# A change to a kernel

A Trainium2 kernel in raw Bass. Each change is traced through the code before it is run; then its result is given, and at the end why.

## The inputs

From the reference program:

~~~python
kernel_name = 'mk_adaln_d2_jaxref_r8_e86b7f'
~~~

The reference program's inputs, by name, type and shape:

~~~text
L0_attn_x: float32 [8, 1024, 128]
L0_attn_Wq: float32 [512, 128]
L0_attn_Wk: float32 [512, 128]
L0_attn_Wv: float32 [1024, 128]
L0_ffn_w_q: float32 [128, 2048]
L0_ffn_bn_gamma: float32 [2048]
L0_ffn_bn_beta: float32 [2048]
L0_ffn_keys: float32 [8, 32, 2, 128]
L0_ffn_down_embed: float32 [1024, 128]
L0_ffn_up_embed: float32 [1024, 128]
L0_c: float32 [8, 128]
L0_wmod: float32 [128, 768]
L1_attn_W_qkva: float32 [384, 128]
L1_attn_gamma: float32 [128]
L1_ffn_W_r: float32 [128, 128]
L1_ffn_W_k: float32 [128, 128]
L1_ffn_W_v: float32 [128, 128]
L1_ffn_mu_r: float32 [128]
L1_ffn_mu_k: float32 [128]
L1_c: float32 [8, 128]
L1_wmod: float32 [128, 768]
~~~

## The kernel

This version passes the check below. Parts that the changes do not touch are left out, as marked.

~~~python
from contextlib import ExitStack
import concourse.bass as bass
from concourse import mybir
P = 128
B, N, D = 8, 1024, 128
TB = N // P
TT = B * TB
H, R = 8, 64
G = 16
NK, TOPK = 32, 8
LAG, DEEP = 5, 8
ROW_STEPS = (4, 5, 6, 7, 8, 9, 11, 12)
OUT_0, OUT_1, WEIGHTS, MAXIMA = 2, 9, 13, 14
LOW_LAG = 2
LN_EPS, BN_EPS, NORM_EPS = 1e-5, 1e-5, 1e-12
HALF = N // 2
# ... lines 17 to 42 left out
def build_attention(nc, x_dram, cT, wmod, w_qk, wv, xt, last_gate, ones, ident, ident_dram, half_neg, bank2, ring, obank, x_scratch, spare, wmod_sb, tile_sum, scales, table_loads):
    with ExitStack() as ctx:
        def sb(name, shape, dt=F32):
            return ctx.enter_context(nc.sbuf_tensor(name, shape, dt))
        def sem(name):
            return ctx.enter_context(nc.semaphore(name))
# ... lines 49 to 65 left out
        mean_var = sb("mean_var", [P, TB, 2])
        var = sb("var", [P, TB])
        rstd = sb("rstd", [P, TB])
# ... lines 69 to 227 left out
        def _(pool):
# ... lines 229 to 239 left out
            def root(n):
                pool.wait_ge(var_ready, n)
                nc.gpsimd.tensor_tensor(rstd[:], var[:], half_neg[:, 0:TB], ALU.pow).then_inc(rstd_ready, 1)
            def half_root(half):
                pool.wait_ge(var_ready, 2 * B + half)
                four = slice(4 * half, 4 * half + 4)
                nc.gpsimd.tensor_tensor(rstd[:, four], var[:, four], half_neg[:, 0:4], ALU.pow).then_inc(rstd_ready, 1)
# ... lines 247 to 300 left out
        def _(act):
            def wait_full(b, at):
                act.wait_ge(ring_full[bank_of(at)], filled(at))
            def turned_h(b, ahead):
                for k in range(2):
                    at = located(b, "t", ahead, k)
                    wait_full(b, at)
                    nc.scalar.activation(hT_f[:, k * HALF:(k + 1) * HALF], ring[bank_of(at)][:], ACT.Identity,
                                         bias=first_cols[:, 0, b + ahead:b + ahead + 1], scale=first_cols[:, 1, b + ahead:b + ahead + 1]).then_inc(hT_f_ready, 1)
            def q_and_k(b, h):
# ... lines 311 to 313 left out
                for k in range(2):
# ... lines 315 to 317 left out
                    bank = ring[bank_of(at)]
                    nc.scalar.activation(q_hh[s][0:R, cols], bank[0:R, :], ACT.Copy).then_inc(hi_ready, 1)
                    nc.scalar.activation(k_hl[s][0:R, cols], bank[R:P, :], ACT.Copy).then_inc(hi_ready, 1)
                    nc.scalar.activation(q_hh[s][R:P, cols], bank[0:R, :], ACT.Copy).then_inc(hi_ready, 1)
            def output_weights(b, h):
# ... lines 323 to 326 left out
                nc.scalar.activation(w_out[h % 2][:, 0:D], ring[bank_of(at)][:, 0:D], ACT.Copy).then_inc(w_ready, 1)
            def sums_out(b, h, half):
# ... lines 329 to 332 left out
                nc.scalar.activation(sums[half][:], obank[half][:], ACT.Copy).then_inc(sum_read, 1)
            def negated_max(b, h):
                for k in range(2):
                    at = located(b, "r", h, k)
                    wait_full(b, at)
                    nc.scalar.activation(q_lm[h % 2][R:R + 1, k * HALF:(k + 1) * HALF], ring[bank_of(at)][0:1, :], ACT.Copy, scale=-1.0).then_inc(neg_ready, 1)
# ... lines 339 to 366 left out
            nc.scalar.activation(silu[:, 0], c_sb[:], ACT.Exp, scale=-1.0).then_inc(exp_done, 1)
# ... lines 368 to 378 left out
        def _(dve):
            nc.vector.memset(half_neg[:], -0.5).then_inc(consts, 1)
# ... lines 381 to 390 left out
            def variance(link):
# ... lines 392 to 394 left out
                nc.vector.tensor_scalar(var[:], mean_var[:, :, 1], LN_EPS, None, ALU.add).then_inc(var_ready, 1)
# ... lines 396 to 440 left out
            def last_moments(link, half):
# ... lines 442 to 448 left out
                nc.vector.tensor_scalar(var[:, four], mean_var[:, four, 1], LN_EPS, None, ALU.add).then_inc(var_ready, 1)
# ... lines 450 to 488 left out
            def q_and_k(b, h):
# ... lines 490 to 492 left out
                for k in range(2):
                    cols = slice(k * HALF, (k + 1) * HALF)
                    bank = ring[bank_of(located(b, "p", h, k))]
                    dve.wait_ge(hi_ready, 6 * g + 3 * k + 3)
                    nc.vector.tensor_tensor(q_lm[s][0:R, cols], bank[0:R, :], q_hh[s][0:R, cols].bitcast(F32), ALU.subtract).then_inc(lo_ready, 1)
                    nc.vector.tensor_tensor(k_hl[s][R:P, cols], bank[R:P, :], k_hl[s][0:R, cols].bitcast(F32), ALU.subtract).then_inc(lo_ready, 1)
# ... lines 499 to 506 left out
            def row_maxima(b, h, i):
                if i == 0 and b * H + h:
                    dve.wait_ge(max_ready, b * H + h)
                for k in range(2):
                    at = located(b, "a", h, i, k)
                    wait_full(b, at)
                    nc.vector.tensor_reduce(maxes[:, i, k:k + 1], ring[bank_of(at)][:], AX.X, ALU.max).then_inc(rows_maxed, 1)
# ... lines 514 to 519 left out
            def gather_output(link, b, h, half):
                g, at = b * H + h, located(b, "o", h, half)
                one, t0 = ring[bank_of(at)], 4 * half
                three = obank[half][:, 0:3 * (D + 1)].rearrange("p (j d) -> p j d", j=3)
# ... lines 524 to 527 left out
                link(nc.vector.reciprocal(recip[:, t0 + 3:t0 + 4], one[:, D:D + 1]))
                if g:
                    dve.wait_ge(ring_o_read, 2 * (g - 1) + half + 2)
                add(t0 + 3, one[:, 0:D]).then_inc(ring_o_read, 1)
                dve.wait_ge(o_full, 2 * g + half + 1)
                link(nc.vector.reciprocal(recip[:, t0:t0 + 3], three[:, :, D]))
                if g:
                    dve.wait_ge(o_read, 6 * (g - 1) + 3 * half + 4)
                for j in range(3):
                    add(t0 + j, three[:, j, 0:D]).then_inc(o_read, 1)
# ... lines 538 to 605 left out
        def _(pe):
            def take(b, at):
# ... lines 608 to 610 left out
                return ring[bank_of(at)]
            def give(at, instruction):
                instruction.then_inc(ring_full[bank_of(at)], 1)
            def turn_h(b, ahead):
                for k in range(2):
                    pe.wait_ge(normed_ready, 2 * (b + ahead) + k + 1)
                    at = located(b, "t", ahead, k)
                    bank = take(b, at)
                    for i in range(4):
                        mm = nc.tensor.transpose(bank[:, i * P:(i + 1) * P], x1_next[:, 4 * k + i, :], ident[:])
                    give(at, mm)
            def q_and_k(b, h, batch):
                pe.wait_ge(hT_l_ready, 2 * batch + 2)
                for k in range(2):
                    at = located(b, "p", h, k)
                    bank, cols = take(b, at), slice(k * HALF, (k + 1) * HALF)
                    nc.tensor.matmul(bank[:], w_qk_l[:, h % H, :], hT_h[:, cols], start=True, stop=False)
                    nc.tensor.matmul(bank[:], w_qk_h[:, h % H, :], hT_l[:, cols], start=False, stop=False)
                    give(at, nc.tensor.matmul(bank[:], w_qk_h[:, h % H, :], hT_h[:, cols], start=False, stop=True))
            def weights_of(b, h):
                at = located(b, "w", h)
                bank = take(b, at)
# ... lines 633 to 635 left out
                give(at, nc.tensor.matmul(bank[:, 0:D], turn_now[:], wv_gated[:, h % H, :], start=True, stop=True))
            def score_rows(b, h, i):
# ... lines 638 to 640 left out
                for k in range(2):
                    at = located(b, "a", h, i, k)
                    bank = take(b, at)
                    give(at, nc.tensor.matmul(bank[:], q_hh[s][:, i * P:(i + 1) * P], k_hl[s][:, k * HALF:(k + 1) * HALF], start=True, stop=True))
            def turn_max(b, h):
                pe.wait_ge(max_ready, b * H + h + 1)
                for k in range(2):
                    at = located(b, "r", h, k)
                    bank = take(b, at)
                    for i in range(4):
                        mm = nc.tensor.matmul(bank[0:1, i * P:(i + 1) * P], row_max[:, 4 * k + i:4 * k + i + 1], ident_r[:], start=True, stop=True)
                    give(at, mm)
            def scores(b, h, s):
# ... lines 654 to 659 left out
                keys, queries = slice(i * P, (i + 1) * P), slice(half * HALF, (half + 1) * HALF)
                nc.tensor.matmul(st[s % 4], k_hl[w][:, keys], q_hh[w][:, queries], start=True, stop=False)
                nc.tensor.matmul(st[s % 4], k_h1[w][:, keys], q_lm[w][:, queries], start=False, stop=True).then_inc(st_full[s % 4], 1)
            def product(b, h, s):
# ... lines 664 to 670 left out
                nc.tensor.matmul(obank[half][:], x1_l[:, i, :], high, start=(i == 0), stop=False)
                nc.tensor.matmul(obank[half][:], x1_h[:, i, :], low, start=False, stop=False)
                nc.tensor.matmul(obank[half][:], x1_h[:, i, :], high, start=False, stop=(i == TB - 1)).then_inc(product_done, 1)
            def outputs(b, h, half):
                g = b * H + h
                at = located(b, "o", h, half)
                bank = take(b, at)
                pe.wait_ge(sum_read, 2 * g + half + 1)
                pe.wait_ge(w_ready, g + 2)
                for j in (3, 0, 1, 2):
                    out = bank[:, 0:D + 1] if j == 3 else obank[half][:, j * (D + 1):(j + 1) * (D + 1)]
# ... lines 682 to 705 left out
            def modulation():
# ... lines 707 to 711 left out
                for k in range(2):
                    mm = nc.tensor.matmul(bank2[0][0:B, k * HALF:k * HALF + 3 * D], silu[:, 1], wmod_sb[:, k * 3 * D:(k + 1) * 3 * D], start=True, stop=True)
# ... lines 714 to 732 left out
            nc.tensor.matmul(bank2[0][:, HALF:N], ones[:], bias_of.rearrange("p g k -> p (g k)"), start=True, stop=True)
# ... lines 734 to 740 left out
def build_product_key_table(nc, a, h2, ones, half_neg, banks, bank2, w_eff, sim_bias, three_ones, neg_mean, tile_sum, spare, wmod_sb, scales,
# ... lines 742 to 744 left out
    with ExitStack() as ctx:
        def sb(name, shape, dt=F32):
            return ctx.enter_context(nc.sbuf_tensor(name, shape, dt))
        def sem(name):
            return ctx.enter_context(nc.semaphore(name))
# ... lines 750 to 757 left out
        var = sb("pk_var", [P, 4, G])
# ... lines 759 to 775 left out
        bias, gram = bank2[0][:, 512:512 + G * NK], bank2[1][:, 0:D]
# ... lines 777 to 784 left out
        def _(act):
            nc.scalar.activation(bias_sb[:], bias[0:96], ACT.Copy).then_inc(bias_out, 1)
            nc.scalar.activation(sim_bias[:], bias[0:96], ACT.Copy).then_inc(bias_out, 1)
            act.wait_ge(sum_done, 2)
            nc.scalar.activation(neg_mean[:], banks[1][:, 0:1], ACT.Copy, scale=-1.0 / ntok).then_inc(mean_ready, 1)
# ... lines 790 to 796 left out
        def _(pool):
# ... lines 798 to 812 left out
            for k in range(2):
                groups = slice(HG * k, HG * k + HG)
                pool.wait_ge(var_ready, k + 1)
                nc.gpsimd.tensor_tensor(var[:, 2, groups], var[:, 1, groups], half_neg[:, 0:HG], ALU.pow).then_inc(rstd_ready, 1)
        @block.vector
        def _(dve):
# ... lines 819 to 826 left out
            for k in range(4):
                groups = slice(4 * k, 4 * k + 4)
# ... lines 829 to 831 left out
                link(nc.vector.tensor_reduce(var[:, 0, groups], prod[:], AX.X, ALU.add))
                if k % 2:
                    two = slice(4 * k - 4, 4 * k + 4)
                    nc.vector.tensor_scalar(var[:, 1, two], var[:, 0, two], BN_EPS, None, ALU.add).then_inc(var_ready, 1)
            for k in range(2):
                groups = slice(HG * k, HG * k + HG)
                dve.wait_ge(rstd_ready, k + 1)
                link(nc.vector.tensor_tensor(var[:, 3, groups], var[:, 2, groups], scales[:, 0, groups], ALU.mult))
                nc.vector.tensor_tensor(keys_s[:, groups], keysT[:, groups], spread(var[:, 3, groups], 2, NK), ALU.mult).then_inc(keys_ready, 1)
            for k in range(2):
                cols = slice(HG * NK * k, HG * NK * k + HG * NK)
# ... lines 843 to 868 left out
SHARE = 32
CODES = 3 * SHARE + 1
OWN = 64
# ... lines 872 to 877 left out
def build_experts(nc, x2, x_scratch, hc, ident, ones, banks, wide, w_eff, sim_bias, three_ones, neg_mean, low_iota, high_iota, early_iota, late_iota, downT, up, hot_rule, gate0, half_neg, later_loads, lead):
    with ExitStack() as ctx:
        def sb(name, shape, dt=F32):
            return ctx.enter_context(nc.sbuf_tensor(name, shape, dt))
        def sem(name):
            return ctx.enter_context(nc.semaphore(name))
# ... lines 884 to 911 left out
        c1, c1_dram, wmod1, wmod1_dram, mod_cols, shift_rows, scale_rows, spare_a, spare_b = lead
# ... lines 913 to 954 left out
        shares_ready = sem("ex_shares")
# ... lines 956 to 975 left out
        def _(sp):
            sp.dma_start(c1[:], c1_dram).then_inc(mod_in, 16)
            sp.dma_start(wmod1[:], wmod1_dram).then_inc(mod_in, 16)
            sp.dma_start(x2[:], x_scratch).then_inc(x_back, 16)
# ... lines 980 to 983 left out
        def _(act):
            def centred(u):
                act.wait_ge(turned_h, u + 1)
                nc.scalar.activation(hcT[:], h_bank[:, 0:2 * P], ACT.Identity, bias=neg_mean[:]).then_inc(hcT_ready, 1)
# ... lines 988 to 996 left out
            def float_ids(u):
# ... lines 998 to 1000 left out
                for dst, s, scale in ((x_part, 0, float(NK)), (y_part, 1, 1.0)):
                    nc.scalar.activation(dst[:], top_i[:, s].rearrange("p g k -> p k g"), ACT.Copy, scale=scale).then_inc(id_parts, 1)
# ... lines 1003 to 1005 left out
            def split_ids(u):
# ... lines 1007 to 1010 left out
                nc.scalar.activation(low_less[:], chosen_u[:, 1, :], ACT.Copy, bias=-127.0).then_inc(cast_done, 1)
            def coarse_shares(u):
                act.wait_ge(shares_ready, u + 1)
                nc.scalar.activation(to_turn[:, 2, :], shares[:], ACT.Copy, scale=W_SCALE).then_inc(coarse_share, 1)
# ... lines 1015 to 1020 left out
            def activations(u, k):
                act.wait_ge(g_full, 2 * u + k + 1)
                nc.scalar.activation(act_g[:, 4 * k:4 * k + 4, :], wide[k][:].rearrange("p (e t) -> p e t", e=4),
                                     ACT.Gelu_apprx_tanh).then_inc(g_ready, 1)
            def lows(u, begin, end):
                for j in range(begin, end):
# ... lines 1027 to 1030 left out
                    nc.scalar.activation(low_hot[:, first:first + 4, :], sim_bank[j % 2][:].rearrange("p (t m) -> p t m", t=4), ACT.Relu).then_inc(lows_read, 1)
# ... lines 1032 to 1039 left out
            def back(u):
                act.wait_ge(out_full, u + 1)
                nc.scalar.activation(x2[:, bass.ds(2 * u, 2), :], turn_bank[:, 0:256].rearrange("p (q d) -> p q d", q=2), ACT.Copy).then_inc(out_read, 1)
            def modulation_rows():
                for n in range(2):
                    act.wait_ge(mod_full, n + 1)
                    both = wide[n][:].rearrange("p (b j d) -> p b j d", b=4, j=2)
                    nc.scalar.activation(shift_rows[:, 4 * n:4 * n + 4, :], both[:, :, 0, :], ACT.Copy).then_inc(mod_read, 1)
                    nc.scalar.activation(scale_rows[:, 4 * n:4 * n + 4, :], both[:, :, 1, :], ACT.Copy, bias=ROOT_D, scale=ROOT_D).then_inc(mod_read, 1)
                act.wait_ge(mod_full, 3)
                nc.scalar.activation(mod_cols[:].rearrange("p j b -> p (j b)"), turn_bank[:, 0:4 * B], ACT.Copy).then_inc(mod_read, 1)
# ... lines 1051 to 1056 left out
            def means(u):
                act.wait_ge(out_read, u + 2)
                nc.scalar.sem_inc(turns, 1)
                for q in range(2):
                    row = x2[:, bass.ds(2 * u + q, 1), :].rearrange("p o d -> p (o d)")
                    last = nc.scalar.activation(scratch[:, 2 + q], row, ACT.Copy, scale=-1.0 / D, accum_out=neg_mu[:, q:q + 1])
                last.then_inc(neg_mu_ready, 1)
            def unit_rows(u):
                act.wait_ge(roots_ready, u + 2)
                nc.scalar.sem_inc(turns, 1)
                for q in range(2):
                    row = hc[:, bass.ds(2 * u + q, 1), :].rearrange("p o d -> p (o d)")
                    nc.scalar.activation(row, row, ACT.Copy, scale=roots[:, 2 + q:3 + q])
            def square_sums(u):
                act.wait_ge(neg_mu_ready, u + 1)
                nc.scalar.sem_inc(turns, 1)
                for q in range(2):
                    row = x2[:, bass.ds(2 * u + q, 1), :].rearrange("p o d -> p (o d)")
                    last = nc.scalar.activation(scratch[:, 4 + q], row, ACT.Square, bias=neg_mu[:, q:q + 1], accum_out=powers[:, q:q + 1])
                last.then_inc(powers_ready, 1)
            def unit_of(u):
# ... lines 1078 to 1094 left out
                back(u)
# ... lines 1096 to 1101 left out
            nc.scalar.activation(silu[:, 0], c1[:], ACT.Exp, scale=-1.0).then_inc(silu_steps, 1)
# ... lines 1103 to 1125 left out
            back(PAIRS - 2)
            lows(PAIRS - 1, SUMS_AT, BLOCKS)
            back(PAIRS - 1)
        @block.vector
        def _(dve):
            def front(u, base):
# ... lines 1132 to 1178 left out
                nc.vector.tensor_tensor(shares[:].rearrange("p (q k h) -> p q h k", q=2, k=TOPK), expd[:].rearrange("p (q h) k -> p q h k", q=2),
                                        spread(tot[:, 1, :].rearrange("p (q h) -> p q h", q=2), 3, TOPK), ALU.mult).then_inc(shares_ready, 1)
# ... lines 1181 to 1204 left out
            def weigh(u):
                dve.wait_ge(g_ready, 2 * u + 2)
                for k in range(2):
                    tok = slice(64 * k, 64 * k + 64)
                    dve.wait_ge(w_full, 4 * u + 2 * k + 2)
                    for q in range(2):
                        w = wide[q][:, 512 * k:512 * k + 512].rearrange("p (t e) -> p e t", e=8)
# ... lines 1212 to 1230 left out
        def _(pe):
# ... lines 1232 to 1245 left out
            def low_square(u, j):
# ... lines 1247 to 1251 left out
                elif not (isinstance(u, int) and u == 0):
# ... lines 1253 to 1257 left out
            def activations(u):
# ... lines 1259 to 1261 left out
                for e in range(8):
                    mm = nc.tensor.matmul(wide[e // 4][:, e % 4 * 2 * P:(e % 4 + 1) * 2 * P], downT[:, e * P:(e + 1) * P], hT[:], start=True, stop=True)
# ... lines 1264 to 1269 left out
            def modulation():
                pe.wait_ge(silu_steps, 5)
                for b in range(B):
                    mm = nc.tensor.matmul(wide[b // 4][:, b % 4 * 2 * D:(b % 4 + 1) * 2 * D], silu_rows[:, b], wmod1[:, 0:2 * D], start=True, stop=True)
# ... lines 1274 to 1278 left out
            def turn(u):
                pe.wait_ge(weights_ready, u + 1)
                pe.wait_ge(cast_done, 2 * u + 1)
                if not (isinstance(u, int) and u == 0):
                    pe.wait_ge(out_read, u)
                if isinstance(u, int) and u == 0:
                    pe.wait_ge(ident_ready, 1)
                for s in range(4):
                    mm = nc.tensor.matmul(turn_bank[:, s * P:(s + 1) * P], to_turn[:, s, :], ident_h[:], start=True, stop=True)
                mm.then_inc(turned, 1)
            def expert_weights(u):
                pe.wait_ge(hots_ready, 2 * u + 2)
                pe.wait_ge(g_ready, 2 * u + 2)
                for t in range(P):
# ... lines 1293 to 1296 left out
                    for part in range(2):
                        for q in range(2):
                            rows = slice(64 * q, 64 * q + 64)
                            mm = nc.tensor.matmul(wide[q][:, 8 * t:8 * t + 8], low_hot[rows, t, :], value_hot[rows, t, part, :],
# ... lines 1301 to 1303 left out
            def combine(u):
# ... lines 1305 to 1311 left out
                for q in range(2):
                    nc.tensor.matmul(turn_bank[:, q * D:(q + 1) * D], ident[:], x2[:, 2 * u + q, :], start=True, stop=False)
# ... lines 1314 to 1325 left out
            turn(0)
# ... lines 1327 to 1330 left out
            with pe.Fori(0, PAIRS - 2) as u:
# ... lines 1332 to 1335 left out
                turn(u + 1)
# ... lines 1337 to 1340 left out
            turn(PAIRS - 1)
# ... lines 1342 to 1346 left out
        def _(pool):
# ... lines 1348 to 1380 left out
            def rows_of_codes(u):
                pool.wait_ge(cast_done, 2 * u + 2)
                for part in range(PARTS):
# ... lines 1384 to 1386 left out
                    some = slice(OWN + SHARE * part, OWN + SHARE * part + SHARE)
                    nc.gpsimd.tensor_tensor(codes[0:SHARE, part, :], to_turn[some, 0, :], low_less[some, :], ALU.mult).then_inc(code_ready, 1)
                    pool.wait_ge(code_ready, 2 * PARTS * u + 2 * part + 1)
                    nc.gpsimd.sem_inc(turns, 1)
                    nc.gpsimd.tensor_copy(codes[SHARE:2 * SHARE, part, :], to_turn[some, 0, :]).then_inc(code_ready, 1)
                    pool.wait_ge(code_ready, 2 * PARTS * u + 2 * part + 2)
            def second_roots(n):
# ... lines 1394 to 1399 left out
                nc.gpsimd.tensor_tensor(roots[:], floored[:], half_neg[:, 0:4], ALU.pow).then_inc(roots_ready, 1)
            def modulated(u, b):
                pool.wait_ge(roots_ready, u + 1)
                nc.gpsimd.sem_inc(turns, 1)
                nc.gpsimd.tensor_tensor(scratch[:, 6:8], x2[:, bass.ds(2 * u, 2), :], spread(neg_mu[:], 2, D), ALU.add).then_inc(scaled_ready, 1)
# ... lines 1405 to 1407 left out
                scale, shift = [spread(t[:, bass.ds(b, 1), :].rearrange("p o d -> p (o d)"), 1, 2) for t in (scale_rows, shift_rows)]
                pool.wait_ge(scaled_ready, 3 * u + 2)
                nc.gpsimd.sem_inc(turns, 1)
                nc.gpsimd.tensor_tensor(scratch[:, 6:8], scratch[:, 6:8], scale, ALU.mult).then_inc(scaled_ready, 1)
# ... lines 1412 to 1416 left out
            nc.gpsimd.memset(floors[:, 0:2], D * LN_EPS).then_inc(codes_made, 1)
# ... lines 1418 to 1430 left out
            def batch_of_units(b):
                for i in range(4):
# ... lines 1433 to 1441 left out
                    elif not (isinstance(b, int) and i == 0):
# ... lines 1443 to 1462 left out
def build_second_layer(nc, x2, units, w_qkva, w_rkv, cols, mod_cols, shift_rows, scale_rows, ident, half_neg, ring, obank, wide, out):
    with ExitStack() as ctx:
        def sb(name, shape, dt=F32):
            return ctx.enter_context(nc.sbuf_tensor(name, shape, dt))
        def sem(name):
            return ctx.enter_context(nc.semaphore(name))
# ... lines 1469 to 1471 left out
        now_cols = sb("l1_now_cols", [P, 2, 2, B])
        prev_cols = sb("l1_prev_cols", [P, 2, 2, B])
        moments = sb("l1_moments", [P, 2, TB, 6])
        mean_var = sb("l1_mean_var", [P, 2, TB, 2])
        var = sb("l1_var", [P, 2, TB])
        rstd = sb("l1_rstd", [P, 2, TB])
# ... lines 1478 to 1482 left out
        mixed = sb("l1_mixed", [P, TB, D])
# ... lines 1484 to 1487 left out
        mix_now = sb("mix_now", [P, 2, N])
        mix_prev = sb("mix_prev", [P, 2, N + 1])
        rgate = sb("rgate", [P, N])
        kact = sb("kact", [P, N])
# ... lines 1492 to 1500 left out
        y_ready = sem("l1_y")
        y_back = sem("l1_y_back")
        x_scanned = sem("l1_x_scanned")
        var2_ready = sem("l1_var2")
        rstd2_ready = sem("l1_rstd2")
        mixed_ready = sem("l1_mixed_ready")
        mix_turned = sem("l1_mix_turned")
        shares_ready = sem("l1_mix_shares")
        xk_ready = sem("l1_xk")
        xr_ready = sem("l1_xr")
        k_full = sem("l1_k_full")
        r_full = sem("l1_r_full")
        relu_ready = sem("l1_relu")
        rgate_ready = sem("l1_rgate")
        kact_ready = sem("l1_kact")
        v_full = sem("l1_v_full")
        rv_ready = sem("l1_rv")
        rv_back = sem("l1_rv_back")
        x_ready = sem("l1_x")
        stored = sem("stored")
        block = ctx.enter_context(nc.Block())
        def half(k):
            return slice(k * HALF, (k + 1) * HALF)
        def some(b, k):
            return slice(b * TB + 4 * k, b * TB + 4 * k + 4)
        gate_a, mix_shift, mix_scale, gate_b = range(4)
        of_r, of_k, of_v = range(3)
        def gate(j, b):
            return mod_cols[:, j, b:b + 1]
        @block.sync
        def _(sp):
            for b in range(B):
                for k in range(2):
                    sp.wait_ge(x_ready, 2 * b + k + 1)
                    sp.dma_start(out[:, some(b, k), :], x2[:, some(b, k), :]).then_inc(stored, 16)
            sp.wait_ge(stored, 32 * B)
# ... lines 1537 to 1557 stand in the diff
        def _(act):
            def last_normed(k):
                act.wait_ge(last_steps, 3)
                for t in range(4 * k, 4 * k + 4):
                    made = nc.scalar.activation(h[:, t], x2[:, (B - 1) * TB + t], ACT.Identity, bias=shift[:, t:t + 1], scale=rstd[:, 0, t:t + 1])
                made.then_inc(last_steps, 1)
            def last_squares(k):
                act.wait_ge(last_steps, 7)
                for t in range(4 * k, 4 * k + 4):
                    made = nc.scalar.activation(units[:, (B - 1) * TB + t], h[:, t], ACT.Square, accum_out=squares[:, t:t + 1])
                made.then_inc(last_steps, 1)
            def last_units(k):
                act.wait_ge(last_steps, 11)
                for t in range(4 * k, 4 * k + 4):
                    made = nc.scalar.activation(units[:, (B - 1) * TB + t], h[:, t], ACT.Copy, scale=r_norm[:, t:t + 1])
                made.then_inc(last_steps, 1)
            def turned_units(b, k):
                act.wait_ge(turned, 2 * b + k + 1)
                nc.scalar.activation(xnT[:, half(k)], ring[k][:], ACT.Copy, scale=gamma_s[:]).then_inc(xnT_ready, 1)
            def decays(b, k):
                act.wait_ge(a_full, 2 * b + k + 1)
                nc.scalar.activation(decay[:, half(k)], ring[k][:], ACT.Sigmoid).then_inc(decay_ready, 1)
            def shares(b, k, j):
                if j == of_k:
                    act.wait_ge(mix_turned, 2 * b + k + 1)
                nc.scalar.activation(mix_now[:, j, half(k)], obank[k][:], ACT.Identity,
# ... lines 1584 to 1599 stand in the diff
                if scanning:
                    turned_units(b + 1, 0)
                    decays(b + 1, 0)
# ... lines 1603 to 1608 stand in the diff
                    decays(b + 1, 1)
                if back:
# ... lines 1611 to 1623 stand in the diff
            def moments_of(which, b, t0, t1):
# ... lines 1625 to 1635 stand in the diff
            def last_modulated(k):
                four = h[:, 4 * k:4 * k + 4]
                dve.wait_ge(last_steps, 5)
                link(nc.vector.scalar_tensor_tensor(four, spread(scale_rows[:, B - 1], 1, 4), 1.0 / ROOT_D, four, ALU.mult, ALU.mult))
                nc.vector.tensor_tensor(four, four, spread(shift_rows[:, B - 1], 1, 4), ALU.add).then_inc(last_steps, 1)
            def last_floor():
                dve.wait_ge(last_steps, 9)
                nc.vector.tensor_scalar(floored[:], squares[:], NORM_EPS * NORM_EPS, None, ALU.max).then_inc(last_steps, 1)
            def scan(b, k):
                dve.wait_ge(decay_ready, 2 * b + k + 1)
                dve.wait_ge(kv_full, 2 * b + k + 1)
                link(nc.vector.tensor_tensor_scan(scanned[:, half(k)], decay[:, half(k)], wide[1][:, half(k)], 0.0 if k == 0 else scanned[:, HALF - 1:HALF], ALU.mult, ALU.add))
            def gated_scan(b, k):
                dve.wait_ge(q_full, 2 * b + k + 1)
                nc.vector.scalar_tensor_tensor(y[:, half(k)], scanned[:, half(k)], gate(gate_a, b), wide[0][:, half(k)], ALU.mult, ALU.mult).then_inc(y_ready, 1)
            def add_scanned(b, k):
                dve.wait_ge(y_back, 2 * b + k + 1)
                nc.vector.tensor_tensor(x2[:, some(b, k)], x2[:, some(b, k)], ring[k][:].rearrange("p (t d) -> p t d", t=4), ALU.add).then_inc(x_scanned, 1)
# ... lines 1654 to 1675 stand in the diff
                link(nc.vector.tensor_scalar(gate_tmp[:, 0], gates, 0.0, 2.0, ALU.is_ge, ALU.mult))
                link(nc.vector.scalar_tensor_tensor(gate_tmp[:, 1], gates, -1.0, gates, ALU.mult, ALU.max))
                link(nc.vector.tensor_scalar(gate_tmp[:, 1], gate_tmp[:, 1], 0.25, None, ALU.max))
                link(nc.vector.scalar_tensor_tensor(gates, gate_tmp[:, 0], -1.0, gate_tmp[:, 1], ALU.add, ALU.mult))
                link(nc.vector.tensor_scalar(mu_rest[:], cols[:, 1:3], -1.0, 1.0, ALU.mult, ALU.add))
                nc.vector.memset(mix_prev[:, :, 0:1], 0.0)
                for j in (of_r, of_k):
                    nc.vector.tensor_scalar(now_cols[:, j], mod_cols[:, mix_shift:mix_scale + 1], cols[:, 1 + j:2 + j], None, ALU.mult)
                    last = nc.vector.tensor_scalar(prev_cols[:, j], mod_cols[:, mix_shift:mix_scale + 1], mu_rest[:, j:j + 1], None, ALU.mult)
                last.then_inc(consts_ready, 1)
            nc.vector.tensor_scalar(gamma_s[:], cols[:, 0:1], ROOT_D, None, ALU.mult).then_inc(consts_ready, 1)
# ... lines 1687 to 1695 stand in the diff
                if back:
                    mix_normed(b, 0)
# ... lines 1698 to 1723 stand in the diff
                for i in range(4):
                    mm = nc.tensor.transpose(bank[:, i * P:(i + 1) * P], src(i), ident[:])
                return mm
            def turn_units(b, k):
                if b == B - 1 and k == 0:
                    pe.wait_ge(last_steps, 13)
                if b:
                    pe.wait_ge(x_scanned, 2 * b - 1 + k)
                turn(ring[k], lambda i: units[:, b * TB + 4 * k + i]).then_inc(turned, 1)
            def qkva_product(j, bank, full):
                def product(b, k):
                    pe.wait_ge(xnT_ready, 2 * b + k + 1)
                    if b and j < 2:
                        pe.wait_ge(y_ready, 2 * b - 1 + k)
                    nc.tensor.matmul(bank(k), w_qkva[:, j * D:(j + 1) * D], xnT[:, half(k)], start=True, stop=True).then_inc(full, 1)
                return product
            a_product = qkva_product(2, lambda k: ring[k][:], a_full)
            kv_product = qkva_product(1, lambda k: wide[1][:, half(k)], kv_full)
            q_product = qkva_product(0, lambda k: wide[0][:, half(k)], q_full)
            def turn_y(b, k):
                pe.wait_ge(y_ready, 2 * b + k + 1)
                pe.wait_ge(decay_ready, 2 * b + k + 1)
# ... lines 1746 to 1811 stand in the diff
            return ctx.enter_context(nc.sbuf_tensor(name, shape, dt))
        bank2 = [ctx.enter_context(nc.psum_tensor(f"bank2_{i}", [P, N], F32)) for i in range(2)]
        ring = [ctx.enter_context(nc.psum_tensor(f"ring{i}", [P, 512], F32)) for i in range(2)]
        obank = [ctx.enter_context(nc.psum_tensor(f"obank{i}", [P, 512], F32)) for i in range(2)]
        xt = sb("xt", [P, TT, D])
        gate0 = sb("gate0", [P, B, D])
        ident = sb("ident_sb", [P, P])
        ones = sb("ones", [P, P])
        half_neg = sb("half_neg", [P, TT])
        w_eff = sb("w_eff", [P, G * NK])
        sim_bias = sb("sim_bias", [96, G * NK], BF16)
        three_ones = sb("three_ones", [96, P], BF16)
        neg_mean = sb("neg_mean", [P, 1])
# ... lines 1825 to 1831 left out
        banks = ring + obank
        build_attention(nc, args["x"], args["c0"], args["wmod0"], args["w_qk"], args["wv"], xt, gate0, ones, ident, args["ident"], half_neg,
                        bank2, ring, obank, out, spare, wmod_sb, tile_sum, scales, table_loads)
        x2 = sb("x2", [P, TT, D])
# ... lines 1836 to 1838 left out
        w_rkv = sb("w_rkv", [P, 3, D])
        cols = sb("cols", [P, 3])
        mod_cols = sb("l1_mod_cols", [P, 4, B])
        shift_rows, scale_rows = spare[0], spare[1]
        later_loads = [(w_qkva, args["w_qkva"]), (w_rkv, args["w_rkv"]), (cols, args["cols"])]
        lead = (c1, args["c1"], wmod1, args["wmod1"], mod_cols, shift_rows, scale_rows, spare[2], spare[3])
        with ExitStack() as experts:
            def ex(name, shape, dt=F32):
                return experts.enter_context(nc.sbuf_tensor(name, shape, dt))
# ... lines 1848 to 1855 left out
            build_product_key_table(nc, args, xt, ones, half_neg, banks, bank2, w_eff, sim_bias, three_ones, neg_mean, tile_sum, spare, wmod_sb, scales,
                                    loads, count, low_iota, high_iota, early_iota, late_iota)
            build_experts(nc, x2, out, xt, ident, ones, banks, bank2, w_eff, sim_bias, three_ones, neg_mean, low_iota, high_iota, early_iota, late_iota, downT, up, hot_rule,
                          gate0, half_neg, later_loads, lead)
        build_second_layer(nc, x2, xt, w_qkva, w_rkv, cols, mod_cols, shift_rows, scale_rows, ident, half_neg, ring, obank, bank2, out)
# ... lines 1861 to 1868 left out
def kernel(**inputs):
# ... lines 1870 to 1874 left out
    lay = {
# ... lines 1876 to 1883 left out
        "w_rkv": np.stack([a["L1_ffn_W_r"].T, a["L1_ffn_W_k"].T, a["L1_ffn_W_v"].T], axis=1),
# ... lines 1885 to 1906 left out
~~~

## The check

Each version is built for the chip and then run in the instruction-level simulator with its race detector on. The run must end, and the outputs must be finite and agree with the reference within bounds. A version can fail by a data race, a semaphore race, a deadlock, NaN or inf, wrong values, a read of memory that it has not written, or a refusal by the build. The simulator fills memory that was never written with NaN and refuses most reads of bytes that still belong to an earlier tile.

## Change 1, to the kernel above

~~~diff
--- before.py
+++ after.py
@@ -1537,21 +1537,23 @@
         @block.gpsimd
         def _(pool):
             def second_rstd(b):
-                pool.wait_ge(var2_ready, b + 1)
-                nc.gpsimd.tensor_tensor(rstd[:, 1], var[:, 1], half_neg[:, 0:TB], ALU.pow).then_inc(rstd2_ready, 1)
+                for k in range(2 if b == B - 1 else 1):
+                    some = slice(4 * k, 4 * k + 4) if b == B - 1 else slice(0, TB)
+                    pool.wait_ge(var2_ready, b + k + 1)
+                    nc.gpsimd.tensor_tensor(rstd[:, 1, some], var[:, 1, some], half_neg[:, some], ALU.pow).then_inc(rstd2_ready, 1)
             def mix(b, k, j, shares, ready):
                 pool.wait_ge(shares_ready, 8 * b + 4 * k + shares)
                 nc.gpsimd.tensor_tensor(mix_now[:, j, half(k)], mix_now[:, j, half(k)], mix_prev[:, j, half(k)], ALU.add).then_inc(ready, 1)
             pool.wait_ge(last_steps, 1)
             nc.gpsimd.tensor_tensor(rstd[:, 0], var[:, 0], half_neg[:, 0:TB], ALU.pow).then_inc(last_steps, 1)
             for b in range(-1, B):
-                if b >= 0:
+                if 0 <= b < B - 1:
                     for k in range(2):
                         mix(b, k, of_k, 2, xk_ready)
                         mix(b, k, of_r, 4, xr_ready)
                 if b + 1 < B:
                     second_rstd(b + 1)
-                if b == 4:
+                if b == 3:
                     pool.wait_ge(last_steps, 10)
                     nc.gpsimd.tensor_tensor(r_norm[:], floored[:], half_neg[:, 0:TB], ALU.pow).then_inc(last_steps, 1)
         @block.scalar
@@ -1584,16 +1586,23 @@
                                      bias=now_cols[:, j, 0, b:b + 1], scale=now_cols[:, j, 1, b:b + 1]).then_inc(shares_ready, 1)
                 nc.scalar.activation(mix_prev[:, j, 1 + k * HALF:1 + (k + 1) * HALF], obank[k][:], ACT.Identity,
                                      bias=prev_cols[:, j, 0, b:b + 1], scale=prev_cols[:, j, 1, b:b + 1]).then_inc(shares_ready, 1)
+            def last_shares(k, j):
+                b = B - 1
+                if j == of_k:
+                    act.wait_ge(mix_turned, 2 * b + k + 1)
+                nc.scalar.activation(mix_prev[:, j, 1 + k * HALF:1 + (k + 1) * HALF], ring[k][:], ACT.Identity,
+                                     bias=mod_cols[:, mix_shift, b:b + 1], scale=prev_cols[:, j, 1, b:b + 1]).then_inc(shares_ready, 1)
             def gates(b, k):
+                k_bank, r_bank = (w[:, half(k)] for w in wide) if b == B - 1 else (o[:] for o in obank)
                 act.wait_ge(k_full, 2 * b + k + 1)
-                nc.scalar.activation(kact[:, half(k)], obank[0][:], ACT.Relu).then_inc(relu_ready, 1)
+                nc.scalar.activation(kact[:, half(k)], k_bank, ACT.Relu).then_inc(relu_ready, 1)
                 act.wait_ge(relu_ready, 2 * b + k + 1)
                 nc.scalar.activation(kact[:, half(k)], kact[:, half(k)], ACT.Square).then_inc(kact_ready, 1)
                 act.wait_ge(r_full, 2 * b + k + 1)
-                nc.scalar.activation(rgate[:, half(k)], obank[1][:], ACT.Sigmoid).then_inc(rgate_ready, 1)
+                nc.scalar.activation(rgate[:, half(k)], r_bank, ACT.Sigmoid).then_inc(rgate_ready, 1)
             act.wait_ge(consts_ready, 1)
             for b in range(-1, B + 1):
-                scanning, back, mixing = b + 1 < B, 0 <= b < B, b > 0
+                scanning, back, mixing = b + 1 < B, 0 <= b < B - 1, b > 0
                 if mixing:
                     gates(b - 1, 0)
                     gates(b - 1, 1)
@@ -1603,6 +1612,10 @@
                     turned_units(b + 1, 1)
                 if b == 0:
                     act.wait_ge(consts_ready, 2)
+                if b in (2, 3):
+                    last_squares(b - 2)
+                if b in (4, 5):
+                    last_units(b - 4)
                 if back:
                     shares(b, 0, of_k)
                 if scanning:
@@ -1611,13 +1624,13 @@
                     shares(b, 0, of_r)
                     shares(b, 1, of_k)
                     shares(b, 1, of_r)
-                if b in (-1, 0):
-                    last_normed(b + 1)
-                if b in (3, 4):
-                    last_squares(b - 3)
-                if b == 5:
-                    last_units(0)
-                    last_units(1)
+                if b == -1:
+                    last_normed(0)
+                    last_normed(1)
+                if b == B - 1:
+                    for k in range(2):
+                        last_shares(k, of_k)
+                        last_shares(k, of_r)
         @block.vector
         def _(dve):
             link = Chain(dve, steps, 0)
@@ -1625,11 +1638,11 @@
                 for t in range(t0, t1):
                     last = nc.vector.bn_stats(moments[:, which, t], x2[:, b * TB + t])
                 return last
-            def variance_of(which, ready):
-                for t in range(TB):
+            def variance_of(which, ready, t0=0, t1=TB):
+                for t in range(t0, t1):
                     last = nc.vector.bn_aggr(mean_var[:, which, t], moments[:, which, t])
                 link(last)
-                nc.vector.tensor_scalar(var[:, which], mean_var[:, which, :, 1], LN_EPS, None, ALU.add).then_inc(ready, 1)
+                nc.vector.tensor_scalar(var[:, which, t0:t1], mean_var[:, which, t0:t1, 1], LN_EPS, None, ALU.add).then_inc(ready, 1)
             def last_shift():
                 dve.wait_ge(last_steps, 2)
                 nc.vector.scalar_tensor_tensor(shift[:], mean_var[:, 0, :, 0], -1.0, rstd[:, 0], ALU.mult, ALU.mult).then_inc(last_steps, 1)
@@ -1654,22 +1667,33 @@
             def second_moments(b, k):
                 dve.wait_ge(x_scanned, 2 * b + k + 1)
                 last = moments_of(1, b, 4 * k, 4 * k + 4)
-                if k:
+                if k or b == B - 1:
                     link(last)
             def mix_normed(b, k):
-                if k == 0:
-                    dve.wait_ge(rstd2_ready, b + 1)
+                if k == 0 or b == B - 1:
+                    dve.wait_ge(rstd2_ready, b + k + 1)
                 if b:
                     dve.wait_ge(mix_turned, 2 * b - 1 + k)
                 for t in range(4 * k, 4 * k + 4):
                     made = nc.vector.tensor_scalar(mixed[:, t], x2[:, b * TB + t], mean_var[:, 1, t, 0:1], rstd[:, 1, t:t + 1], ALU.subtract, ALU.mult)
                 made.then_inc(mixed_ready, 1)
             def gated(b, k):
+                if b == B - 1:
+                    dve.wait_ge(rgate_ready, 2 * b + k + 1)
                 dve.wait_ge(v_full, 2 * b + k + 1)
                 nc.vector.scalar_tensor_tensor(rgate[:, half(k)], rgate[:, half(k)], gate(gate_b, b), obank[k][:], ALU.mult, ALU.mult).then_inc(rv_ready, 1)
             def add_mixed(b, k):
+                bank = (ring if b == B - 1 else obank)[k]
                 dve.wait_ge(rv_back, 2 * b + k + 1)
-                nc.vector.tensor_tensor(x2[:, some(b, k)], x2[:, some(b, k)], obank[k][:].rearrange("p (t d) -> p t d", t=4), ALU.add).then_inc(x_ready, 1)
+                nc.vector.tensor_tensor(x2[:, some(b, k)], x2[:, some(b, k)], bank[:].rearrange("p (t d) -> p t d", t=4), ALU.add).then_inc(x_ready, 1)
+            def last_bias():
+                dve.wait_ge(xk_ready, 2 * B - 2)
+                dve.wait_ge(xr_ready, 2 * B - 2)
+                link(nc.vector.tensor_copy(mix_prev[:, :, 0:1], now_cols[:, :, 0, B - 1:B]))
+            def last_mix(k, j, ready):
+                b = B - 1
+                dve.wait_ge(shares_ready, 8 * b + 2 * k + 2)
+                nc.vector.scalar_tensor_tensor(mix_now[:, j, half(k)], ring[k][:], now_cols[:, j, 1, b:b + 1], mix_prev[:, j, half(k)], ALU.mult, ALU.add).then_inc(ready, 1)
             def mixing_cols():
                 link(nc.vector.tensor_scalar(mod_cols[:, mix_scale], mod_cols[:, mix_scale], 1.0, None, ALU.add))
                 gates = mod_cols[:, 0:4:3]
@@ -1687,9 +1711,9 @@
             mixing_cols()
             link(moments_of(0, B - 1, 0, TB))
             variance_of(0, last_steps)
-            for b in range(-1, B + 1):
-                scanning, back, mixing = b + 1 < B, 0 <= b < B, b > 0
-                if b == 5:
+            for b in range(-1, B - 1):
+                back, mixing = b >= 0, b > 0
+                if b == 4:
                     last_floor()
                 if mixing:
                     gated(b - 1, 0)
@@ -1698,26 +1722,40 @@
                 if mixing:
                     gated(b - 1, 1)
                     add_mixed(b - 1, 0)
-                if scanning:
-                    scan(b + 1, 0)
+                scan(b + 1, 0)
                 if back:
                     mix_normed(b, 1)
-                if scanning:
-                    gated_scan(b + 1, 0)
+                gated_scan(b + 1, 0)
                 if mixing:
                     add_mixed(b - 1, 1)
-                if scanning:
-                    scan(b + 1, 1)
-                    add_scanned(b + 1, 0)
-                    gated_scan(b + 1, 1)
-                    second_moments(b + 1, 0)
-                    add_scanned(b + 1, 1)
-                    second_moments(b + 1, 1)
-                    variance_of(1, var2_ready)
+                scan(b + 1, 1)
                 if b == -1:
                     last_shift()
-                if b in (1, 2):
-                    last_modulated(b - 1)
+                add_scanned(b + 1, 0)
+                gated_scan(b + 1, 1)
+                second_moments(b + 1, 0)
+                if b + 1 == B - 1:
+                    variance_of(1, var2_ready, 0, 4)
+                add_scanned(b + 1, 1)
+                second_moments(b + 1, 1)
+                variance_of(1, var2_ready, 4 if b + 1 == B - 1 else 0)
+                if b in (0, 1):
+                    last_modulated(b)
+            last_bias()
+            mix_normed(B - 1, 0)
+            gated(B - 2, 0)
+            mix_normed(B - 1, 1)
+            last_mix(0, of_k, xk_ready)
+            gated(B - 2, 1)
+            last_mix(0, of_r, xr_ready)
+            last_mix(1, of_k, xk_ready)
+            add_mixed(B - 2, 0)
+            last_mix(1, of_r, xr_ready)
+            add_mixed(B - 2, 1)
+            gated(B - 1, 0)
+            gated(B - 1, 1)
+            add_mixed(B - 1, 0)
+            add_mixed(B - 1, 1)
         @block.tensor
         def _(pe):
             def turn(bank, src):
@@ -1746,66 +1784,86 @@
                 turn(ring[k], lambda i: y[:, (4 * k + i) * P:(4 * k + i + 1) * P]).then_inc(y_back, 1)
             def turn_mixed(b, k):
                 pe.wait_ge(mixed_ready, 2 * b + k + 1)
-                if b:
+                if 0 < b < B - 1:
                     pe.wait_ge(x_ready, 2 * b - 1 + k)
-                turn(obank[k], lambda i: mixed[:, 4 * k + i]).then_inc(mix_turned, 1)
+                turn((ring if b == B - 1 else obank)[k], lambda i: mixed[:, 4 * k + i]).then_inc(mix_turned, 1)
             def k_product(b, k):
                 pe.wait_ge(xk_ready, 2 * b + k + 1)
-                if k:
+                if b == B - 1:
+                    pe.wait_ge(y_ready, 2 * B)
+                elif k:
                     pe.wait_ge(relu_ready, 2 * b + 1)
                 else:
                     pe.wait_ge(shares_ready, 8 * b + 4)
-                nc.tensor.matmul(obank[0][:], w_rkv[:, of_k], mix_now[:, of_k, half(k)], start=True, stop=True).then_inc(k_full, 1)
+                nc.tensor.matmul(wide[0][:, half(k)] if b == B - 1 else obank[0][:], w_rkv[:, of_k], mix_now[:, of_k, half(k)], start=True, stop=True).then_inc(k_full, 1)
             def r_product(b, k):
                 pe.wait_ge(xr_ready, 2 * b + k + 1)
-                if k:
+                if b == B - 1:
+                    pe.wait_ge(y_ready, 2 * B)
+                elif k:
                     pe.wait_ge(rgate_ready, 2 * b + 1)
                 else:
                     pe.wait_ge(shares_ready, 8 * b + 8)
-                nc.tensor.matmul(obank[1][:], w_rkv[:, of_r], mix_now[:, of_r, half(k)], start=True, stop=True).then_inc(r_full, 1)
+                nc.tensor.matmul(wide[1][:, half(k)] if b == B - 1 else obank[1][:], w_rkv[:, of_r], mix_now[:, of_r, half(k)], start=True, stop=True).then_inc(r_full, 1)
             def v_product(b, k):
-                pe.wait_ge(relu_ready if k == 0 else rgate_ready, 2 * b + 2)
+                if b == B - 1:
+                    pe.wait_ge(x_ready, 2 * b - 1 + k)
+                else:
+                    pe.wait_ge(relu_ready if k == 0 else rgate_ready, 2 * b + 2)
                 pe.wait_ge(kact_ready, 2 * b + k + 1)
                 nc.tensor.matmul(obank[k][:], w_rkv[:, of_v], kact[:, half(k)], start=True, stop=True).then_inc(v_full, 1)
             def turn_rv(b, k):
                 pe.wait_ge(rv_ready, 2 * b + k + 1)
-                turn(obank[k], lambda i: rgate[:, (4 * k + i) * P:(4 * k + i + 1) * P]).then_inc(rv_back, 1)
-            for b in range(-1, B + 1):
-                scanning, back, mixing = b + 1 < B, 0 <= b < B, b > 0
+                turn((ring if b == B - 1 else obank)[k], lambda i: rgate[:, (4 * k + i) * P:(4 * k + i + 1) * P]).then_inc(rv_back, 1)
+            for b in range(-1, B - 1):
+                back, mixing = b >= 0, b > 0
                 if mixing:
                     k_product(b - 1, 0)
-                if scanning:
-                    turn_units(b + 1, 0)
+                turn_units(b + 1, 0)
                 if back:
                     turn_y(b, 1)
                 if mixing:
                     r_product(b - 1, 0)
                     k_product(b - 1, 1)
                     r_product(b - 1, 1)
-                if scanning:
-                    turn_units(b + 1, 1)
+                turn_units(b + 1, 1)
                 if mixing:
                     v_product(b - 1, 0)
                     v_product(b - 1, 1)
-                if scanning:
-                    a_product(b + 1, 0)
+                a_product(b + 1, 0)
                 if mixing:
                     turn_rv(b - 1, 0)
-                if scanning:
-                    kv_product(b + 1, 0)
-                    q_product(b + 1, 0)
+                kv_product(b + 1, 0)
+                q_product(b + 1, 0)
                 if back:
                     turn_mixed(b, 0)
                 if mixing:
                     turn_rv(b - 1, 1)
-                if scanning:
-                    a_product(b + 1, 1)
-                    kv_product(b + 1, 1)
+                a_product(b + 1, 1)
+                kv_product(b + 1, 1)
                 if back:
                     turn_mixed(b, 1)
-                if scanning:
-                    turn_y(b + 1, 0)
-                    q_product(b + 1, 1)
+                turn_y(b + 1, 0)
+                q_product(b + 1, 1)
+            k_product(B - 2, 0)
+            turn_y(B - 1, 1)
+            r_product(B - 2, 0)
+            k_product(B - 2, 1)
+            r_product(B - 2, 1)
+            v_product(B - 2, 0)
+            turn_mixed(B - 1, 0)
+            v_product(B - 2, 1)
+            turn_rv(B - 2, 0)
+            turn_mixed(B - 1, 1)
+            k_product(B - 1, 0)
+            turn_rv(B - 2, 1)
+            r_product(B - 1, 0)
+            k_product(B - 1, 1)
+            r_product(B - 1, 1)
+            v_product(B - 1, 0)
+            v_product(B - 1, 1)
+            turn_rv(B - 1, 0)
+            turn_rv(B - 1, 1)
 def build(nc, args, out):
     with ExitStack() as ctx:
         def sb(name, shape, dt=F32):
~~~

### Trace

1. The diff by hunk, with B=8 and TB=8.
 - Pool: `second_rstd(7)` becomes two halves; `mix` stops at b=6; the `r_norm` step moves to b==3.
 - ACT: new `last_shares` reads `ring[k]` and writes `mix_prev`; `gates(7)` reads `wide`; `last_squares` moves to b=2,3, `last_units` to 4,5, `last_normed` to -1.
 - DVE: half-range `variance_of`; changed waits in `mix_normed` and `gated`; `add_mixed(7)` reads `ring`; new `last_bias` and `last_mix`; `last_shift` and `last_modulated` move earlier; unrolled tail.
 - PE: batch 7 puts mixed turns and rv turns in `ring`, k and r products in `wide`, v products in `obank`; unrolled tail.

2. Variance counts. Batches 0 to 6 bring `var2_ready` to 7; batch 7 adds 8 (tiles 0-3) and 9 (tiles 4-7). Pool waits `b + k + 1`, 8 then 9, and lifts `rstd2_ready` to 8 and 9. `mix_normed(7,k)` waits the same. Could the second half's write of `var[:,1,4:8]` meet Pool's read? Pool reads only 0:4 on the first trip. Both halves follow `rstd2_ready` 7, which DVE met in `mix_normed(6,0)`. The local `some` hides the outer function only inside `second_rstd`, where it is only a slice. The counts agree.

3. `second_moments(7,0)` now links, so `bn_aggr` on tiles 0-3 follows its `bn_stats`; `variance_of` links again before `tensor_scalar`. The Trainium skill's VectorE page warns that a same-engine read after write needs a wait; `link` keeps its place at these points. Chain's body is left out.

4. `last_steps`: variance 1, Pool 2, `last_shift` 3, `last_normed` 4 and 5, `last_modulated` 6 and 7 (DVE b=0,1), `last_squares` 8 and 9 (ACT b=2,3), `last_floor` 10 (DVE b=4), Pool 11, `last_units` 12 and 13 (ACT b=4,5). Every producer waits for the preceding stage's total: 1, 2, 3, 5, 7, 9, 10, 11. PE waits 13 in `turn_units(7,0)`. No wait can be met by another stage's increment.

5. Do the moved steps lock? Pool b=3 finishes `mix(3)` and `second_rstd(4)`, then waits 10. DVE b=4 opens with `last_floor`, waiting 9 from ACT b=3, placed after `turned_units(4,1)`. That needs `x_scanned` 8, from DVE b=2. DVE b=3 needs `decays(4,1)` later in ACT b=3, and `turn_y(4,1)` in PE b=4 behind `k_product(3,0)`, whose `xk_ready` 7 comes from `mix(3,0)`, before Pool's wait. ACT b=4 holds at 11 after `turned_units(5,1)`, and DVE's path to `last_floor` needs nothing after that. For the first trip, `last_shift` follows `scan(0,1)`, whose decay precedes `last_normed` on ACT. No cycle.

6. The algebra of the last mix. Earlier, now and prev each carried their own bias: shift·mu and shift·(1-mu). `last_shares` gives `mix_prev` the whole `mod_cols[:, mix_shift, 7]`, and `last_mix` adds `ring * now scale` without bias. The sum is the same. Column 0 has no previous token: it needs only shift·mu, and `last_bias` copies `now_cols[:, :, 0, 7:8]`, shape [P,2,1], into `mix_prev[:, :, 0:1]`. The second half's column 512 comes from `last_shares(0)`, which writes 1 to 512. The values are covered.

7. `mix_prev` ownership: does ACT overwrite it while Pool still reads for batch 6? `last_shares(0, of_k)` waits only `mix_turned` 15. That needs `mixed_ready` 15, made by `mix_normed(7,0)` after `last_bias`, which waits `xk_ready` and `xr_ready` 14, Pool's final values. The order holds through DVE and PE. It also separates Pool's increments of those semaphores from DVE's 15 and 16.

8. `shares_ready` ends batch 6 at 56; the four last shares make 57 to 60. `last_mix` waits `8*7 + 2k + 2`, 58 and 60, so both ACT reads of `ring[k]` are over before DVE reads that bank. The PSUM page makes even ACT and DVE reads of one bank a collision; the count closes it.

9. `ring` reuse: `turn_mixed(7,k)` waits `mixed_ready` 15+k, issued after `add_scanned(7,1)`, whose result DVE awaited at `x_scanned` 16; decays were read before `turn_y`. `turn_rv(7,k)` waits `rv_ready` 15+k from `gated(7,k)`, which follows every `last_mix`. Clear on both uses.

10. `wide` reuse: `k_product(7)` and `r_product(7)` wait `y_ready` 16. `gated_scan(7,1)` comes after `scan(7,1)`, so both `wide[0]` and `wide[1]` have been read. Each half is 512 fp32, one bank. `gates` unpacks two views, k from `wide[0]`, r from `wide[1]`, as PE writes them.

11. `obank` reuse: `v_product(7,k)` waits `x_ready` 13+k, the increments of `add_mixed(6,k)`, the last readers. `kact_ready` 15+k supplies the operand. The removed rgate dependency in this wait is replaced in `gated` by `rgate_ready` 15+k.

12. `mix_now`, `rgate` and `kact` overwrites. `last_mix(0, of_k)` follows `gated(6,0)`, which waits `v_full` 13; PE issues all four k and r products of batch 6 before that v product, and the TensorE page has matmuls completing in program order. `gates(7,0)` writes `kact` after `k_full` 15, behind both v products of 6; it writes `rgate` after `r_full` 15, behind both `turn_rv(6,*)`. Ordered.

13. Tail progress. PE: k60, y71, r60, k61, r61, v60, mixed70, v61, rv60, mixed71, k70, rv61, r70, k71, r71, v70, v71, rv70, rv71. DVE's `mix_normed(7,1)` needs only `mix_turned` 14, `rstd2_ready` 9 and gated(6,0) before it. k70 needs `last_mix(0, of_k)`, fed by ACT after mixed70. rv61 needs `gated(6,1)`, next on DVE. `last_mix(1)` needs mixed71, issued before k70. `add_mixed(6,0)` needs rv60; `add_mixed(6,1)` needs rv61, behind k70 only. Everything advances, and `x_ready` ends at 16 for SP.

14. Operands: `last_mix` has one PSUM tensor, one SBUF tensor and an SBUF pointer scalar; Pool touches only SBUF. The riskiest new access is ACT's write of `mix_prev` after Pool's batch 6 reads, closed by `last_bias` waiting `2 * B - 2` ahead of `mix_normed(B - 1, 0)`. Nothing found fails, so the forecast is a pass, with residual doubt in left-out lines.

Verdict before the run: it passes the check (chance of passing: 88 in 100).

### Result

The version passed the check.

## Why change 1 passed

A near version failed with a data race:

~~~text
RaceCondition: Single-core race (core 0)
READ(rgate) without proper synchronization with prior op WRITE(rgate) which is Activation instruction #4233, but this READ is only synchronized with Activation instructions through #4232.
Prior Instruction I-31273 : ACT Activation wait:S[l1_r_full]>=15 out=[dt.float32@rgate_set:[[1024, 128], [1, 512]]] in=[dt.float32@bank2_1_set:[[1024, 128], [1, 512]], 0, 1, 0] func=ActivationFunctionType.Sigmoid  update:S[l1_rgate]++1
[cut]
~~~

From that version to this one:

~~~diff
--- before.py
+++ after.py
@@ -1679,4 +1679,6 @@
                 made.then_inc(mixed_ready, 1)
             def gated(b, k):
+                if b == B - 1:
+                    dve.wait_ge(rgate_ready, 2 * b + k + 1)
                 dve.wait_ge(v_full, 2 * b + k + 1)
                 nc.vector.scalar_tensor_tensor(rgate[:, half(k)], rgate[:, half(k)], gate(gate_b, b), obank[k][:], ALU.mult, ALU.mult).then_inc(rv_ready, 1)
~~~

One place that the change opens is DVE's read of `rgate` in `gated(7, k)`. For earlier batches `v_product` waits `relu_ready if k == 0 else rgate_ready` at `2 * b + 2`. For batch 7 the change swaps that wait for `x_ready`, so `v_full` no longer carries the Sigmoid's completion. What remains, `kact_ready` at `2 * b + k + 1`, covers only the Square, which ACT issues before the Sigmoid of the same half.

The added lines `if b == B - 1:` and `dve.wait_ge(rgate_ready, 2 * b + k + 1)` make DVE wait 15 and 16, the Sigmoids' own increments.

Without them the near version's run reports READ(rgate) against an ACT Sigmoid that waits `l1_r_full` >= 15 and reads `bank2_1`, which is batch 7, half 0. The read was synchronized through ACT #4232 and the write is #4233. That is one instruction short, and #4232 is likely the Square counted by `kact_ready`. The message as printed does not name the reading instruction; likely it is `gated(7, 0)`. The rule, that the reader must be synchronized with the write's completion, here by a wait on an increment of the write or of a later compute instruction of its engine, comes from the message and the code.

On a chip. No chip run of this version is shown, and a pass in the simulator leaves that open.

The trace in hindsight. The forecast was right. Step 11 decided it: it noticed that the rgate dependency leaves `v_product` and that `gated` takes it up by `rgate_ready` 15+k. Step 8's counts, 57 to 60 with waits 58 and 60, recount correctly, as do step 4's thirteen `last_steps` values. Step 3 rests partly on left-out lines, since `Chain`'s body is not printed. The pass settles that doubt for the simulator only. Step 14 named the `mix_prev` overwrite as riskiest; the near run shows that the `rgate` read was a place that did break.

To carry over. When a change replaces a wait on a producer chain, list every buffer that the old wait covered for later readers on other engines. Where no drain or barrier orders the pair, check that each reader regains a wait, directly or through another engine, on the increment of the last write or of a later compute instruction of its engine, not on an earlier instruction of the same engine.
